# Metaformer of four attention blocks and five mixture-of-experts blocks

A Trainium2 kernel in raw Bass, and a series of changes to it. Each change is traced through the code, then its result is given.

The kernel walks `BLOCKS`, and every engine runs its own stream ordered by counting semaphores. In an attention block PE computes the scores of six head pairs into banks alternating between (6, 7) and (0, 1), DVE takes row maxima, ACT writes the exponentials into `probs[:, p % 2]`, and DVE and Pool scale that slot in place by `rinv`. PE then transposes `probs` into banks 2 and 3, ACT and DVE copy the result to `pT[:, p % 3]`, and PE sums the values of two pairs into one `B_O` bank, which ACT copies to `oT`. A PE transpose is a matmul, and the Trainium skill's page "TensorE: Matmul & The Clock Gate" states that matmuls complete in program order, so an increment on the last of a PE series covers the whole series. `PAIRS` is 6, `GROUPS` is 3 and `TT` is 2, so each pair adds 4 to `exp_ready` and 2 to `s_psum`, `nmax_ready` and `rinv_ready`.

## The inputs

The reference program's inputs, by name, type and shape:

~~~text
x: float32 [1, 16, 16, 192]
L0_conv_wq: float32 [12, 16, 192]
L0_conv_bq: float32 [12, 16]
L0_conv_wk: float32 [12, 16, 192]
L0_conv_bk: float32 [12, 16]
L0_conv_wv: float32 [12, 16, 192]
L0_conv_bv: float32 [12, 16]
L0_conv_rel_pos_h: float32 [31, 16]
L0_conv_rel_pos_w: float32 [31, 16]
L0_conv_proj_w: float32 [192, 192]
L0_conv_proj_b: float32 [192]
L0_ffn_Wg: float32 [192, 8]
L0_ffn_W1: float32 [8, 192, 768]
L0_ffn_b1: float32 [8, 768]
L0_ffn_W2: float32 [8, 768, 192]
L0_ffn_b2: float32 [8, 192]
L1_conv_qkv_w: float32 [192, 576]
L1_conv_qkv_b: float32 [576]
L1_conv_proj_w: float32 [192, 192]
L1_conv_proj_b: float32 [192]
L1_conv_rel_pos_h: float32 [63, 16]
L1_conv_rel_pos_w: float32 [63, 16]
L1_ffn_Wr: float32 [192, 8]
L1_ffn_br: float32 [8]
L1_ffn_Wfc: float32 [8, 192, 768]
L1_ffn_bfc: float32 [8, 768]
L1_ffn_Wproj: float32 [8, 768, 192]
L1_ffn_bproj: float32 [8, 192]
L2_conv_qkv_w: float32 [192, 576]
L2_conv_qkv_b: float32 [576]
L2_conv_proj_w: float32 [192, 192]
L2_conv_proj_b: float32 [192]
L2_conv_rel_pos_h: float32 [63, 16]
L2_conv_rel_pos_w: float32 [63, 16]
L2_ffn_ln1_w: float32 [192]
L2_ffn_ln2_w: float32 [192]
L2_ffn_c_attn_w: float32 [576, 192]
L2_ffn_c_proj_w: float32 [192, 192]
L2_ffn_w_g: float32 [8, 192]
L2_ffn_c_fc: float32 [8, 192, 768]
L2_ffn_c_proj_e: float32 [8, 768, 192]
L3_conv_gate_w: float32 [8, 192]
L3_conv_w1: float32 [8, 768, 192]
L3_conv_b1: float32 [8, 768]
L3_conv_w2: float32 [8, 192, 768]
L3_conv_b2: float32 [8, 192]
L3_conv_ws1: float32 [768, 192]
L3_conv_bs1: float32 [768]
L3_conv_ws2: float32 [192, 768]
L3_conv_bs2: float32 [192]
L3_ffn_Wg_s: float32 [1, 192, 384]
L3_ffn_Wu_s: float32 [1, 192, 384]
L3_ffn_Wd_s: float32 [1, 384, 192]
L3_ffn_Wg_r: float32 [8, 192, 384]
L3_ffn_Wu_r: float32 [8, 192, 384]
L3_ffn_Wd_r: float32 [8, 384, 192]
L3_ffn_W_router: float32 [192, 8]
L3_ffn_expert_bias: float32 [8]
~~~

## The kernel

This version passes the check below. Parts that the changes do not touch are left out, as marked.

~~~python
from contextlib import ExitStack
import concourse.bass as bass
from concourse import mybir
F32 = mybir.dt.float32
F32R = mybir.dt.float32r
U32 = mybir.dt.uint32
ALU = mybir.AluOpType
ACT = mybir.ActivationFunctionType
AX = mybir.AxisListType
P = 128
SIDE = 16
T = SIDE * SIDE
TT = T // P
C = 192
KC = 2
CH = C // KC
CR = C - P
NH = 12
HD = C // NH
SLOT = 64
PAIRS = NH // 2
GROUPS = NH // 4
REL = 2 * SIDE - 1
RELS = 2 * REL
RELW = RELS * NH
RELH = RELW // KC
E = 8
HB = 3
SB = 2
SC = 2 * SB
CAP = 64
NEG = -3.0e38
CONST = {}
# ... lines 34 to 38 left out
CONST_W = _at
ATTN = (dict(rel=True, eps=1e-6), dict(rel=True, eps=1e-6), dict(rel=True, eps=1e-6), dict(rel=False, eps=1e-5))
MOE = (
# ... lines 42 to 47 left out
BASE = [sum(m["n"] for m in MOE[:i] if not m["cap"]) for i in range(len(MOE) + 1)]
EP = E // 2
SHIFT = (0, 0, 0, 0, 1)
USED = ((0, 0), (4, 4), (8, 8), (9, 9), (14, 13))
FUNC = {"relu": ACT.Relu, "gelu_tanh": ACT.Gelu_apprx_tanh, "gelu": ACT.Gelu, "glu": ACT.Silu}
BLOCKS = (("attn", 0), ("moe", 0), ("attn", 1), ("moe", 1), ("attn", 2), ("attn", 3), ("moe", 2), ("moe", 3), ("moe", 4))
LN_WEIGHT = {("attn", 3): 0, ("moe", 2): 1}
def metaformer_kernel(nc, a, out):
    ctx = ExitStack()
    with ctx:
        def sb(name, shape, dt=F32):
            return ctx.enter_context(nc.sbuf_tensor(name, shape, dt))
        def sem(name):
            return ctx.enter_context(nc.semaphore(name))
# ... lines 62 to 135 left out
        scratch = nc.dram_tensor("rel_scratch", [3, T, RELW], F32, kind="Internal").ap()
        bank = [ctx.enter_context(nc.psum_tensor(f"bank{i}", [P, 512], F32)) for i in range(8)]
        B_QT0, B_QK, B_REL, B_V = (0, 2), (1, 2), (3, 4, 5, 6), 7
        B_KT, B_QT = (0, 1, 2), (3, 4, 5)
        B_S, B_PT, B_O, B_PROJ = ((6, 7), (0, 1)), (2, 3), (4, 5, 4), (6, 7)
        B_H, B_Y, B_R, B_B2 = (0, 1, 2), (3, 4), 5, 6
        B_LN, B_WARM = (7, 6), 0
        B_XD, B_HP, B_HT, B_YP, B_SUM = (0, 1), ((0, 1), (2, 3)), (5, 6), 7, 4
# ... lines 144 to 186 left out
        def w1_cols(w, b):
            w = w[:, :] if len(w.shape) == 2 else w[:, :, :].rearrange("p k n -> p (k n)")
            return w.rearrange("p (k n) -> p k n", k=KC)[:, :, b * 2 * P:(b + 1) * 2 * P]
        def ln_bank(t, rows):
            return bank[B_LN[t]][0:rows, 0:KC * P].rearrange("p (k n) -> p k n", k=KC)
        def keys_of(n, t):
            return (t + 1) * P if n == 3 else T
        def scores_bank(p, h):
            return bank[B_S[p % 2][h]][:, :].rearrange("p (t k) -> p t k", t=TT)
        def head_rows(h):
            return slice(h * SLOT, (h + 1) * SLOT)
        def kT_copies(n, by_act):
            return 3 + (2 if by_act else 1) * n
        def looped(m):
            return (MOE[m]["n"] - 1) // 2
        def split_count(m):
            return m + 1 if m < 2 else m
        def rel_ap(i, t, along):
            step_h, step_w = SIDE * RELW, RELW
            if along == 0:
                first_at, step_h = t * (SIDE // TT) * NH, step_h + NH
            else:
                first_at, step_w = REL * NH, step_w + NH
            return bass.AP(scratch.tensor, i * T * RELW + t * P * RELW + first_at,
                           [[step_h, SIDE // TT], [step_w, SIDE], [1, SIDE * NH]])
        def sides(n):
            return 1 if n == 0 else 2
        def rel_copies(n, t):
            return sum(TT * sides(i) for i in range(n)) + (t + 1) * sides(n)
        def kw_bank(i, row):
            return bank[B_REL[i]][row:row + SIDE, 0:3 * P].rearrange("p (a k) -> p a k", a=3)
        def kw_rows(i, head):
            row = head * SLOT + HD + SIDE
            return kT[row:row + SIDE, 3 * (i // 2):3 * (i // 2) + 3, (i % 2) * P:(i % 2 + 1) * P]
        block = ctx.enter_context(nc.Block())
        @block.sync
        def _(sp):
            def load_expert(m, j, i):
# ... lines 225 to 231 left out
                elif s in (6, 7):
                    sp.wait_ge(s_psum, len(ATTN) * PAIRS * TT)
                elif m == 3 and first:
                    sp.wait_ge(yp_psum, 1)
# ... lines 236 to 244 left out
            def load_attn(i):
                if i:
                    sp.dma_start(wqkv[:, i], a[f"A{i}_wqkv"]).then_inc(aw_in[i], 16)
                if ATTN[i]["rel"]:
                    sp.dma_start(bq_col[:, i], a[f"A{i}_bq"]).then_inc(aw_in[i], 16)
                    sp.dma_start(reltab[:, i], a[f"A{i}_reltab"]).then_inc(aw_in[i], 16)
                    sp.dma_start(bqkv[:, i], a[f"A{i}_bqkv"].partition_broadcast(P)).then_inc(aw_in[i], 16)
                    sp.dma_start(bproj[:, i], a[f"A{i}_bproj"].partition_broadcast(P)).then_inc(aw_in[i], 16)
                sp.dma_start(wproj[:, i], a[f"A{i}_wproj"]).then_inc(aw_in[i], 16)
            def load_small(m):
                sp.dma_start(wr[0:a[f"M{m}_wr"].shape[0], m], a[f"M{m}_wr"]).then_inc(mw_in[m], 16)
                if MOE[m]["rbias"]:
                    for t in range(TT):
                        sp.dma_start(rbias[:, m // 4, t], a[f"M{m}_rbias"].partition_broadcast(P)).then_inc(mw_in[m], 16)
                if MOE[m]["b"]:
                    n = MOE[m]["n"]
                    k = (0, 1, None, 2)[m]
                    sp.dma_start(b1[:, k, 0:n * 2 * HB], a[f"M{m}_b1"]).then_inc(mw_in[m], 16)
                    sp.dma_start(b2[0:n, k], a[f"M{m}_b2"]).then_inc(mw_in[m], 16)
            sp.dma_start(x[:, :, :], a["x"].rearrange("(t p) c -> p t c", p=P)).then_inc(x_in, 16)
            sp.dma_start(ident, a["consts"][:, CONST["ident"]]).then_inc(ident_in, 16)
            sp.dma_start(wqkv[:, 0], a["A0_wqkv"]).then_inc(wqkv0_in, 16)
            load_attn(0)
# ... lines 268 to 313 left out
        def _(pool):
            def ln(n):
                pool.wait_ge(var_ready, n + 1)
                pool.tensor_tensor(rstd[:, :], var_eps[:, :], minus_half[:, :], ALU.pow).then_inc(rstd_ready, 1)
# ... lines 318 to 322 left out
            pool.memset(k_st[:, :, :, :], 0.0).then_inc(pool_ready, 1)
            pool.memset(v_st[:, :, :, :], 0.0).then_inc(pool_ready, 1)
            pool.memset(kT[:, :, :], 0.0).then_inc(pool_ready, 1)
            pool.memset(gates[:, :, E:E + 1], 1.0).then_inc(pool_ready, 1)
# ... lines 327 to 335 left out
            def attn(n):
                if not ATTN[n]["rel"]:
                    pool.wait_ge(qT_psum, 3 * n)
                    pool.memset(q_st[:, :, :, HD:HD + 2 * SIDE], 0.0).then_inc(q_clear, 1)
                for p in range(PAIRS):
                    g = n * PAIRS + p
                    for h in range(1 if p == 0 else 0, 2):
                        pool.wait_ge(rinv_ready, 2 * g + h + 1)
                        pr = probs[:, p % 2, h]
                        pool.tensor_tensor(pr, pr, rinv[:, p % 2, h].unsqueeze(2).broadcast_to([P, TT, T]), ALU.mult).then_inc(p_ready, 1)
            def split(m, j, i):
                s = (i + SHIFT[m]) % 2
# ... lines 348 to 394 left out
        def _(act):
# ... lines 396 to 411 left out
            def attn(n):
# ... lines 413 to 434 left out
                def exps(p):
                    for h in range(2):
                        act.wait_ge(nmax_ready, 2 * (n * PAIRS + p) + h + 1)
                        for t in range(TT):
                            act.activation(probs[:, p % 2, h, t, 0:keys_of(n, t)], scores_bank(p, h)[:, t, 0:keys_of(n, t)], ACT.Exp,
                                           bias=nmax[:, p % 2, h, t:t + 1],
                                           accum_out=rsum[:, p % 2, h, t:t + 1]).then_inc(exp_ready, 1)
                def outputs(g):
                    act.wait_ge(o_psum, n * GROUPS + g + 1)
                    act.activation(oT[:, g, :], bank[B_O[g]][:, 0:T], ACT.Copy).then_inc(o_ready, 1)
                exps(0)
                exps(1)
                for p in range(PAIRS):
                    act.wait_ge(pT_psum, n * PAIRS + p + 1)
                    act.activation(pT[:, p % 3, 0].rearrange("p h t -> p (h t)"), bank[B_PT[0]][:, :], ACT.Copy).then_inc(pT_act, 1)
                    if p + 2 < PAIRS:
                        exps(p + 2)
                    if p and p % 2 == 0:
                        outputs(p // 2 - 1)
                outputs(GROUPS - 1)
            def split(m, j, i, b):
                s = (i + SHIFT[m]) % 2
                if b == 0:
                    act.wait_ge(w1_in[s], 16 * (j + USED[m][s] + 1))
                act.activation(w1_cols(w1_hi, b), w1_cols(w1[s], b), ACT.Copy).then_inc(w1_hi_ready, 1)
            def places():
                act.wait_ge(xd_psum, 1)
                act.activation(xdT[:, 0], bank[B_XD[0]][0:CH, :], ACT.Copy, scale=lnw[:, 1, 0:1]).then_inc(xd_act, 1)
                def gelu(ep):
                    for b in range(2):
                        act.wait_ge(hp_psum, 2 * ep + b + 1)
                        if ep and b:
                            act.wait_ge(hpT_psum, 2 * ep)
                        act.activation(hplace[:, b * 384:(b + 1) * 384], bank[B_HP[ep % 2][b]][:, 0:384], ACT.Gelu)\
                            .then_inc(hp_ready, 1)
                gelu(0)
                act.wait_ge(combT_psum, 2)
                act.activation(combT[:, 2:4, :].rearrange("p a t -> p (a t)"), bank[B_HT[1]][:, :], ACT.Copy).then_inc(combT_act, 1)
                for ep in range(EP):
                    act.wait_ge(hpT_psum, 2 * ep + 1)
                    act.activation(hplaceT[:, 0:384], bank[B_HT[0]][:, 0:384], ACT.Copy).then_inc(hpT_act, 1)
                    if ep + 1 < EP:
                        gelu(ep + 1)
            def moe(m, k):
                cfg = MOE[m]
                def logit_exps():
                    act.wait_ge(negm_ready, m + 1)
                    for t in range(TT):
                        act.activation(expl[:, t, :], logits[:, t, :], ACT.Exp, bias=nmax_l[:, t:t + 1]).then_inc(expl_ready, 1)
                if cfg["b"]:
                    act.wait_ge(mw_in[m], {0: 48, 1: 80, 3: 48}[m])
                def expert(j, i, last=False):
                    g = BASE[m] + i
                    for b in range(HB):
# ... lines 489 to 494 left out
                        else:
# ... lines 496 to 500 left out
                            ins.then_inc(h_ready, 1)
                        if not cfg["split2"] and not last:
                            split(m, j + i, 1 - i, b)
                    for b in range(HB if cfg["split2"] and not last else 0):
                        split(m, j + i, 1 - i, b)
                if cfg["cap"]:
# ... lines 507 to 524 left out
            for kind, n in BLOCKS:
                if kind == "moe" and n != 2:
                    for b in range(HB):
                        split(n, 0, 0, b)
# ... lines 529 to 535 left out
        def _(pe):
            def x_transposed(k, n):
                wide = P if BLOCKS[k][0] == "moe" and BLOCKS[k][1] != 2 else CH
                stay_warm(9 if BLOCKS[k] == ("attn", 3) else 5)
                if k == 0:
                    pe.wait_ge(ident_in, 16)
                for t in range(TT):
                    pe.wait_ge(xn_ready, 2 * n + t + 1)
                    for c in range(KC):
                        ins = pe.transpose(bank[B_LN[t]][0:wide, c * P:(c + 1) * P], xn[:, t, c * wide:(c + 1) * wide], ident)
                    ins.then_inc(xT_psum, 1)
                stay_warm(2 if BLOCKS[k][0] == "moe" else 1)
            def stay_warm(times, b=B_WARM):
                for _ in range(times):
                    pe.matmul(bank[b][:, 0:T], warm[:, 0:P], warm[:, :], start=True, stop=True)
            def attn(n, k):
# ... lines 552 to 563 left out
                def values(*tiles):
                    for t in tiles:
                        for c in range(KC):
                            ins = pe.matmul(bank[B_V][:, t * C:(t + 1) * C], xT[0:CH, c, t * P:(t + 1) * P],
                                            wqkv[:, n, c, 2 * C:3 * C], start=(c == 0), stop=(c == KC - 1))
                        ins.then_inc(v_psum, 1)
# ... lines 570 to 582 left out
                        ins = pe.matmul(bank[B_QK[t]][:, 0:2 * C], xT[0:CH, c, t * P:(t + 1) * P], wqkv[:, n, c, 0:2 * C],
                                        start=(c == 0), stop=(c == KC - 1))
                    ins.then_inc(qk_psum, 1)
                if not ATTN[n]["rel"]:
                    values(0, 1)
                if n == 0:
                    pe.wait_ge(rel_dve, TT)
                    pe.wait_ge(rel_act, TT)
                    for i in range(4):
                        half, key_rows = i // 2, range(i % 2 * (SIDE // 2), (i % 2 + 1) * (SIDE // 2))
                        for kh in key_rows:
                            tokens = qTs[:, half, :].rearrange("p (h w) -> p w h", w=SIDE)[:, kh, :]
                            offsets = reltab[:, 0, (REL + SIDE - 1 - kh) * NH // 2:(REL + 2 * SIDE - 1 - kh) * NH // 2]\
                                .rearrange("p (r a h) -> p h r a", r=SIDE, h=2)
                            for head in range(2):
                                row = head * SLOT + HD + SIDE
                                at = (kh - key_rows[0]) * SIDE
                                ins = pe.matmul(kw_bank(i, row)[:, :, at:at + SIDE].rearrange("p a k -> p k a"), tokens,
                                                offsets[:, head], start=True, stop=True)
                        ins.then_inc(kw_psum, 1)
                if n == 0:
                    pe.wait_ge(kst_ready, 2 * TT)
                pe.wait_ge(k_ready, TT * (n + 1))
                for b in range(3):
                    if b == 1:
                        pe.wait_ge(q_ready, TT * (n + 1))
                    for p in range(2):
                        for t in range(TT):
                            h = 2 * (2 * b + p)
                            ins = pe.transpose(bank[B_KT[b]][:, p * T + t * P:p * T + (t + 1) * P],
                                               k_st[:, t, h:h + 2, :].rearrange("p h s -> p (h s)"), ident)
                    ins.then_inc(kT_psum, 1)
                pe.wait_ge(v_ready, n + 1)
                stay_warm(3 if n < 3 else 0, B_V)
                if n == 0:
                    pe.wait_ge(kw_act, 4)
                    pe.wait_ge(kw_dve, 4)
                if ATTN[n]["rel"]:
                    pe.wait_ge(q_rel_ready, rel_copies(n, TT - 1))
                else:
                    pe.wait_ge(q_clear, 1)
                for b in range(3):
                    for p in range(2):
                        for t in range(TT):
                            h = 2 * (2 * b + p)
                            ins = pe.transpose(bank[B_QT[b]][:, p * T + t * P:p * T + (t + 1) * P],
                                               q_st[:, t, h:h + 2, :].rearrange("p h s -> p (h s)"), ident)
                    ins.then_inc(qT_psum, 1)
                def scores(p):
                    if p == 0:
                        pe.wait_ge(kT_act, kT_copies(n, True))
                        pe.wait_ge(kT_dve, kT_copies(n, False))
                        pe.wait_ge(qT_act, 2 * n + 1)
                    if p == 2:
                        pe.wait_ge(qT_dve, n + 1)
                    if p == 4:
                        pe.wait_ge(qT_act, 2 * n + 2)
                    for t in range(TT):
                        for h in range(2):
                            ins = pe.matmul(scores_bank(p, h)[:, t, 0:keys_of(n, t)], qT[head_rows(h), p, t * P:(t + 1) * P],
                                            kT[head_rows(h), p, 0:keys_of(n, t)], start=True, stop=True)
                            if t == TT - 1:
                                ins.then_inc(s_psum, 1)
                def project(g):
                    pe.wait_ge(o_ready, GROUPS * n + g + 1)
                    for t in range(TT):
                        ins = pe.matmul(bank[B_PROJ[t]][:, 0:C], oT[:, g, t * P:(t + 1) * P], wproj[:, n, g, :],
                                        start=(g == 0), stop=(g == GROUPS - 1))
                        if g == GROUPS - 1:
                            ins.then_inc(proj_psum, 1)
                scores(0)
                scores(1)
                def probs_transposed(p):
                    if p:
                        pe.wait_ge(pT_act, n * PAIRS + p)
                        pe.wait_ge(pT_dve, n * PAIRS + p)
                    for h in range(2):
                        if p == 0 and h == 0:
                            pe.wait_ge(p_ready_dve, n + 1)
                        else:
                            pe.wait_ge(p_ready, (2 * PAIRS - 1) * n + 2 * p + h)
                        for t in range(TT):
                            for kt in range(keys_of(n, t) // P):
                                ins = pe.transpose(bank[B_PT[kt]][:, h * T + t * P:h * T + (t + 1) * P],
                                                   probs[:, p % 2, h, t, kt * P:(kt + 1) * P], ident)
                    ins.then_inc(pT_psum, 1)
                def values_summed(g):
                    pe.wait_ge(pT_act, n * PAIRS + 2 * g + 2)
                    pe.wait_ge(pT_dve, n * PAIRS + 2 * g + 2)
                    if g == 2:
                        pe.wait_ge(o_ready, GROUPS * n + 1)
                    for kt in range(TT):
                        first_q = kt * P if n == 3 else 0
                        for head in range(4):
                            ins = pe.matmul(bank[B_O[g]][32 * head:32 * (head + 1), first_q:T], v_st[:, kt, 4 * g + head, :],
                                            pT[:, (2 * g + head // 2) % 3, kt, head % 2, first_q:T], start=(kt == 0),
                                            stop=(kt == TT - 1), skip_group_check=(n == 3))
                    ins.then_inc(o_psum, 1)
                pe.wait_ge(qT_dve, n + 1)
                stay_warm(2 if n == 3 else 1, B_PT[0])
                for p in range(PAIRS):
                    if p == 0:
                        probs_transposed(0)
                        scores(2)
                        pe.wait_ge(qT_act, 2 * n + 2)
                        continue
                    if p + 2 < PAIRS:
                        pe.wait_ge(p_ready, (2 * PAIRS - 1) * n + 2 * p + 1)
                        scores(p + 2)
                    probs_transposed(p)
                    if p % 2 == 0:
                        values_summed(p // 2 - 1)
                    if p == PAIRS - 2:
                        project(0)
                    if p == PAIRS - 1:
                        project(1)
                values_summed(GROUPS - 1)
                project(GROUPS - 1)
            def places():
                stay_warm(5)
                pe.wait_ge(sel_ready, 1)
                earlier, ones = consts[:, CONST["earlier"]], consts[:, CONST["ones"]]
                pe.matmul(bank[B_R][:, 64:64 + E], earlier, sel[:, 0, :], start=True, stop=True)
                pe.matmul(bank[B_R][:, 64 + E:64 + 2 * E], ones, sel[:, 0, :], start=True, stop=False)
                pe.matmul(bank[B_R][:, 64 + E:64 + 2 * E], earlier, sel[:, 1, :], start=False, stop=True)\
                    .then_inc(pos_psum, 1)
                stay_warm(2)
                for t in range(TT):
                    pe.wait_ge(disp_ready, t + 1)
                    for c in range(KC):
                        ins = pe.matmul(bank[B_XD[c]][0:CH, :], xn[:, t, c * CH:(c + 1) * CH], disp[:, t],
                                        start=(t == 0), stop=(t == TT - 1))
                ins.then_inc(xd_psum, 1)
                def up(ep):
                    for ab in range(2):
                        s = 2 * ep + ab
                        times = (USED[2][s] if s < 2 else 0) + 1
                        pe.wait_ge(w1_in[s], 16 * times)
                        pe.wait_ge(w2_in[s], 16 * times)
                    for b in range(2):
                        for c in range(KC):
                            for ab in range(2):
                                e = 2 * ep + ab
                                ins = pe.matmul(bank[B_HP[ep % 2][b]][ab * CAP:(ab + 1) * CAP, 0:384],
                                                xdT[:, c, e * CAP:(e + 1) * CAP],
                                                w1[e][0:CH, c * 768 + b * 384:c * 768 + (b + 1) * 384],
                                                start=(c == 0), stop=(c == KC - 1))
                        ins.then_inc(hp_psum, 1)
                def add(ep):
                    pe.wait_ge(yp_ready, ep + 1)
                    if ep == 0:
                        pe.wait_ge(combT_act, 1)
                        pe.wait_ge(combT_dve, 1)
                    for t in range(TT):
                        ins = pe.matmul(bank[B_SUM][:, t * C:(t + 1) * C], combT[:, ep, t * P:(t + 1) * P], yplace[:, :],
                                        start=(ep == 0 and t == 0), stop=(ep == EP - 1), skip_group_check=True)
                    if ep == EP - 1:
                        ins.then_inc(sum_psum, 1)
# ... lines 741 to 745 left out
                for b in range(2):
                    for p in range(2):
                        for t in range(TT):
                            ep = 2 * b + p
                            ins = pe.transpose(bank[B_HT[b]][:, p * T + t * P:p * T + (t + 1) * P],
                                               comb[:, t, ep * P:(ep + 1) * P], ident)
                    ins.then_inc(combT_psum, 1)
                for ep in range(EP):
                    if ep + 1 < EP:
                        up(ep + 1)
                    for b in range(2):
                        pe.wait_ge(hp_ready, 2 * ep + b + 1)
                        if ep == 0 and b == 0:
                            pe.wait_ge(combT_dve, 1)
                        if ep == 0 and b == 1:
                            pe.wait_ge(combT_act, 1)
                        for c in range(HB):
                            ins = pe.transpose(bank[B_HT[b]][:, c * P:(c + 1) * P],
                                               hplace[:, (b * HB + c) * P:(b * HB + c + 1) * P], ident)
                        ins.then_inc(hpT_psum, 1)
                    if ep:
# ... lines 767 to 779 left out
            def moe(m, k):
                cfg = MOE[m]
                pe.wait_ge(mw_in[m], {0: 48, 1: 80, 2: 32, 3: 48, 4: 48}[m])
                def router():
                    pe.wait_ge(xT_act, k + 1)
                    pe.wait_ge(xT_dve, k + 1)
                    for t in range(TT):
                        for c in range(KC):
                            rows = CH if cfg["cap"] else (P, CR)[c]
                            ins = pe.matmul(bank[B_R][:, t * E:(t + 1) * E], xT[0:rows, c, t * P:(t + 1) * P],
                                            wr[0:rows, m, c, :], start=(c == 0), stop=(c == KC - 1))
                    ins.then_inc(r_psum, 1)
                def expert(j, i, last=False):
                    g = BASE[m] + i
                    s = (i + SHIFT[m]) % 2
                    glu = cfg["act"] == "glu"
                    very_first = isinstance(j, int) and j == 0 and i == 0
                    if very_first:
                        pe.wait_ge(xT_lo_ready, TT * split_count(m))
                    for b in range(HB):
                        if very_first and b == 1:
                            router()
                        pe.wait_ge(w1_lo_ready, 3 * (2 * j + g) + b + 1)
# ... lines 803 to 815 left out
                    def whole(c, t):
                        ins = pe.matmul(bank[B_Y[t]][:, 0:C], hid[:, c, t * P:(t + 1) * P], w2[s][:, c * C:(c + 1) * C],
                                        start=(c == 0), stop=(c == nc2 - 1), skip_group_check=cfg["split2"])
                        if c == nc2 - 1:
                            ins.then_inc(y_psum, 1)
                    def halves(c, t):
                        tok = slice(t * P, (t + 1) * P)
                        out = bank[B_Y[t]]
                        if last:
                            for part in range(2):
                                pe.matmul(out[:, 0:C], hid_hi[:, c, tok], w2_hl[:, c, part], start=False, stop=False, skip_group_check=True)
                        else:
                            pe.matmul(out[:, 0:2 * C], hid_hi[:, c, tok], w2_hl[:, c].rearrange("p a n -> p (a n)"),
                                      start=False, stop=(c == SC - 1), skip_group_check=True)
                        ins = pe.matmul(out[:, 0:C], hid_lo[:, c, tok], w2_hl[:, c, 0], start=False, stop=(c == SC - 1),
                                        skip_group_check=True)
                        if c == SC - 1:
                            ins.then_inc(y_psum, 1)
                        if c == 1 and t == TT - 1:
                            ins.then_inc(w2_used, 1)
                    def wait_whole(c):
                        if glu:
                            pe.wait_ge(glu_ready, 3 * (2 * j + g - BASE[4]) + c + 1)
                        elif c % 2 == 0:
                            pe.wait_ge(h_ready, 3 * (2 * j + g) + c // 2 + 1)
                    def wait_halves(c):
                        if c % 2 == 0:
                            pe.wait_ge(hid_lo_ready, SB * (2 * j + g) + c // 2 + 1)
                            pe.wait_ge(w2_lo_ready, SB * (2 * j + g) + c // 2 + 1)
# ... lines 845 to 849 left out
                    for c in range(0 if glu else together):
                        wait_halves(c)
                        for t in range(TT):
                            halves(c, t)
                    for t in range(TT if last and not glu else 0):
                        for c in range(together, SC):
                            if t == 0:
# ... lines 857 to 864 left out
                if cfg["b"]:
                    pe.wait_ge(gates_ready, m + 1)
                    for t in range(TT):
                        ins = pe.transpose(bank[B_R][0:n, T + t * P:T + (t + 1) * P], gates[:, t, 0:n], ident)
                    ins.then_inc(gT_psum, 1)
                with pe.Fori(1, looped(m)) as j:
# ... lines 871 to 890 left out
        def _(dve):
            own = [0]
            def then(ins):
                own[0] += 1
                ins.then_inc(dve_own, 1)
            def settle():
                dve.wait_ge(dve_own, own[0])
# ... lines 898 to 917 left out
            def x_transposed(k, weight):
                kind, n = BLOCKS[k]
                split_too = kind == "moe" and not MOE[n]["cap"]
                rows = P if split_too else CH
                for t in range(TT if split_too else 0):
# ... lines 923 to 934 left out
            def attn(n):
# ... lines 936 to 948 left out
                def values():
                    dve.wait_ge(v_psum, TT * (n + 1))
                    for t in range(TT):
                        vp = bank[B_V][:, t * C:(t + 1) * C].rearrange(heads, h=NH)
                        if ATTN[n]["rel"]:
                            ins = dve.tensor_tensor(v_st[:, t, :, 0:HD], vp, bqkv[:, n, 2 * C:3 * C].rearrange(heads, h=NH), ALU.add)
                        else:
                            ins = dve.tensor_copy(v_st[:, t, :, 0:HD], vp)
                    ins.then_inc(v_ready, 1)
                if ATTN[n]["rel"]:
# ... lines 959 to 996 left out
                        dve.tensor_copy(q_st[:, t, :, HD + along * SIDE:HD + (along + 1) * SIDE],
                                        rel[:, t, along].rearrange("p r n -> p n r")).then_inc(q_rel_ready, 1)
                if ATTN[n]["rel"]:
                    for t in range(TT):
                        then(dve.tensor_tensor(xb[:, t, :], src[:, t, :], bproj[:, n, :], ALU.add))
                dve.wait_ge(qT_psum, 3 * n + 2)
                dve.tensor_copy(qT[:, 2:4, :].rearrange("p a t -> p (a t)"), bank[B_QT[1]][:, :]).then_inc(qT_dve, 1)
                def row_max(p, *heads):
                    for h in heads or range(2):
                        dve.wait_ge(s_psum, 2 * (n * PAIRS + p) + h + 1)
                        if n == 3:
                            mask = consts[:, CONST["causal"]].unsqueeze(1).broadcast_to([P, TT, P])
                            own_keys = bank[B_S[p % 2][h]][:, 0:TT * (T - P) + TT * P].rearrange("p (a k) -> p a k", k=P)[:, 0:4:3]
                            then(dve.tensor_tensor(own_keys, own_keys, mask, ALU.add))
                            settle()
                            for t in range(TT):
                                ins = dve.tensor_reduce(nmax[:, p % 2, h, t:t + 1], scores_bank(p, h)[:, t, 0:keys_of(n, t)], AX.X,
                                                        ALU.max, negate=True)
                            ins.then_inc(nmax_ready, 1)
                        else:
                            dve.tensor_reduce(nmax[:, p % 2, h, :], scores_bank(p, h), AX.X, ALU.max, negate=True).then_inc(nmax_ready, 1)
                def recip(p, h):
                    dve.wait_ge(exp_ready, 4 * (n * PAIRS + p) + 2 * (h + 1))
                    dve.reciprocal(rinv[:, p % 2, h], rsum[:, p % 2, h]).then_inc(rinv_ready, 1)
                row_max(0)
                row_max(1, 0)
                recip(0, 0)
                dve.wait_ge(rinv_ready, 2 * n * PAIRS + 1)
                pr = probs[:, 0, 0]
                dve.tensor_tensor(pr, pr, rinv[:, 0, 0].unsqueeze(2).broadcast_to([P, TT, T]), ALU.mult).then_inc(p_ready_dve, 1)
                recip(0, 1)
                row_max(1, 1)
                for p in range(PAIRS):
                    if p + 1 < PAIRS:
                        for h in range(2):
                            recip(p + 1, h)
                    if p and p + 2 < PAIRS:
                        row_max(p + 2)
                    dve.wait_ge(pT_psum, n * PAIRS + p + 1)
                    first_q = P if n == 3 else 0
                    dve.tensor_copy(pT[:, p % 3, 1, :, first_q:T],
                                    bank[B_PT[1]][:, :].rearrange("p (h t) -> p h t", h=2)[:, :, first_q:T]).then_inc(pT_dve, 1)
                    if p == 0:
                        row_max(2)
                settle()
                at = []
                for t in range(TT):
                    dve.wait_ge(proj_psum, TT * n + t + 1)
                    then(dve.tensor_tensor((tln if n == 3 else x)[:, t], bank[B_PROJ[t]][:, 0:C], (tln if n == 3 else xb)[:, t], ALU.add))
                    at.append(own[0])
                return at
            def split(m, j, i, b):
                s = (i + SHIFT[m]) % 2
                dve.wait_ge(w1_hi_ready, 3 * (2 * j + BASE[m] + i) + b + 1)
                dve.tensor_tensor(w1_cols(w1_lo, b), w1_cols(w1[s], b), w1_cols(w1_hi, b).bitcast(F32), ALU.subtract)\
                    .then_inc(w1_lo_ready, 1)
            def moe(m):
                cfg = MOE[m]
                iota = consts[:, CONST["iota"]]
                dve.wait_ge(r_psum, m + 1)
                lp = bank[B_R][:, 0:TT * E].rearrange("p (t e) -> p t e", t=TT)
                if cfg["rbias"]:
                    dve.wait_ge(mw_in[m], {1: 80, 4: 48}[m])
                    then(dve.tensor_tensor(logits[:, :, :], lp, rbias[:, m // 4], ALU.add))
                else:
                    then(dve.tensor_copy(logits[:, :, :], lp))
                settle()
                for t in range(TT):
                    then(dve.max(top8[:, t, :], logits[:, t, :]))
                settle()
                dve.tensor_scalar(nmax_l[:, :], top8[:, :, 0], -1.0, None, ALU.mult).then_inc(negm_ready, 1)
# ... lines 1068 to 1075 left out
                for t in range(TT):
                    ins = dve.scalar_tensor_tensor(sel[:, t, :], iota, top_f[:, t, 1:2], first[:, t, :], ALU.is_equal, ALU.add)
                    if cfg["cap"] and t:
                        ins.then_inc(sel_ready, 1)
                    else:
# ... lines 1081 to 1109 left out
                def hidden(j, i, last=False):
                    for b in range(HB):
                        if cfg["act"] == "glu":
                            dve.wait_ge(silu_ready, 3 * (2 * j + i) + b + 1)
                            dve.tensor_tensor(hid[:, b, :], silu_g[:, b, :], bank[B_H[b]][:, T:2 * T], ALU.mult)\
                                .then_inc(glu_ready, 1)
                        if cfg["split2"] and b >= HB - SB:
                            part = b - (HB - SB)
                            sb2 = 2 * part
# ... lines 1119 to 1121 left out
                            dve.tensor_tensor(hid_lo[:, sb2:sb2 + 2, :], hid[:, 2 * b:2 * b + 2, :],
                                              hid_hi[:, sb2:sb2 + 2, :].bitcast(F32), ALU.subtract).then_inc(hid_lo_ready, 1)
                        if not cfg["split2"] and not last:
                            split(m, j + i, 1 - i, b)
                    for b in range(HB if cfg["split2"] and not last else 0):
                        split(m, j + i, 1 - i, b)
                def add(j, i, last=False):
                    g = BASE[m] + i
                    def low(t):
                        dve.wait_ge(y_psum, 2 * (2 * j + g) + t + 1)
                        dve.scalar_tensor_tensor(x[:, t, :], bank[B_Y[t]][:, C:2 * C], gates[:, t, bass.ds(2 * j + i, 1)],
                                                 x[:, t, :], ALU.mult, ALU.add).then_inc(acc_part, 1)
                    def high(t):
                        dve.wait_ge(y_psum, 2 * (2 * j + g) + t + 1)
                        if cfg["split2"] and not last:
                            dve.wait_ge(acc_part, 2 * (2 * j + g - (split_count(m) - 1)) + t + 1)
                        dve.scalar_tensor_tensor(x[:, t, :], bank[B_Y[t]][:, 0:C], gates[:, t, bass.ds(2 * j + i, 1)],
                                                 x[:, t, :], ALU.mult, ALU.add).then_inc(acc_done, 1)
                    if last:
                        for t in range(TT):
                            high(t)
                            if t < TT - 1 and m < len(MOE) - 1:
                                dve.wait_ge(acc_done, 2 * (BASE[m + 1] - 1) + t + 1)
                                then(dve.bn_stats(stats[:, t, :], x[:, t, :]))
# ... lines 1146 to 1189 left out
            for k, (kind, n) in enumerate(BLOCKS):
# ... lines 1191 to 1201 left out
                x_transposed(k, LN_WEIGHT.get((kind, n)))
                for b in range(1, HB if kind == "moe" and n != 2 else 1):
                    split(n, 0, 0, b)
                at = (attn if kind == "attn" else moe)(n)
                from_t = TT - 1 if kind == "moe" and n != 2 else 0
def _layout(i):
    import numpy as np
    def rows(w):
        return np.ascontiguousarray(w.reshape(KC, CH, -1).transpose(1, 0, 2))
    def heads_padded(w):
        p = np.zeros((GROUPS, 4, 32, w.shape[1]), w.dtype)
        p[:, :, :HD] = w.reshape(GROUPS, 4, HD, -1)
        return np.ascontiguousarray(p.reshape(GROUPS, P, -1).transpose(1, 0, 2))
    def rel_table(th, tw, n):
        t = np.zeros((NH // KC, HD, RELS, NH // KC), th.dtype)
        tw = tw[:REL]
        both = np.concatenate([th[:REL], tw if n else tw[::-1]], 0).T
        for h in range(NH // KC):
            t[h, :, :, h] = both
        return np.ascontiguousarray(t.reshape(CH, RELH))
    def rows_twice(w):
        return np.ascontiguousarray(np.stack([w[:P], np.concatenate([w[P:], w[P:]], 0)], 1))
    def up_twice(w):
        return np.stack([rows_twice(v).reshape(P, -1) for v in w], 0)
    def up(w):
        return np.ascontiguousarray(w.reshape(w.shape[0], KC, CH, -1).transpose(0, 2, 1, 3).reshape(w.shape[0], CH, -1))
    def down(w):
        n = w.shape[0]
        return np.ascontiguousarray(w.reshape(n, -1, P, C).transpose(0, 2, 1, 3).reshape(n, P, -1))
    def cols(b):
        return np.ascontiguousarray(b.reshape(b.shape[0], -1, P).transpose(2, 0, 1).reshape(P, -1))
# ... lines 1233 to 1278 left out
def kernel(**inputs):
# ... lines 1280 to 1285 left out
    for name, v in _layout({k: _np.asarray(v) for k, v in inputs.items()}).items():
        v = _np.ascontiguousarray(v)
        arrays[f"in_{name}_dram"] = v
        args[name] = nc.dram_tensor(f"in_{name}_dram", v.shape, _mybir.dt.from_np(v.dtype), kind="ExternalInput").ap()
    out = nc.dram_tensor("out_dram", (T, C), F32, kind="ExternalOutput").ap()
# ... lines 1291 to 1294 left out
~~~

## The check

Each version is built for the chip and then run in the instruction-level simulator with its race detector on. The run must end, and the outputs must be finite and agree with the reference within bounds. A version can fail by a data race (a PSUM bank conflict among them), a semaphore race, a deadlock, NaN or inf, wrong values, a read of memory that it has not written, or a refusal by the build. The simulator fills memory that was never written with NaN and refuses most reads of bytes that still belong to an earlier tile.

## Change 1, to the kernel above

~~~diff
--- before.py
+++ after.py
@@ -657,10 +657,7 @@
                         pe.wait_ge(pT_act, n * PAIRS + p)
                         pe.wait_ge(pT_dve, n * PAIRS + p)
                     for h in range(2):
-                        if p == 0 and h == 0:
-                            pe.wait_ge(p_ready_dve, n + 1)
-                        else:
-                            pe.wait_ge(p_ready, (2 * PAIRS - 1) * n + 2 * p + h)
+                        pe.wait_ge(exp_ready, 4 * (n * PAIRS + p) + 2 * (h + 1))
                         for t in range(TT):
                             for kt in range(keys_of(n, t) // P):
                                 ins = pe.transpose(bank[B_PT[kt]][:, h * T + t * P:h * T + (t + 1) * P],
~~~

The change makes `probs_transposed` wait on `exp_ready` for each head instead of on `p_ready_dve` and `p_ready`. Two things are to be checked: whether the in-place multiply of `probs` by `rinv` is complete before the PE transposes read that slice, and whether `exps(p + 2)` rewrites `probs[:, p % 2]` only after every earlier access to that slot has finished.

In block 0 ACT fills `probs[:, 0, 0]` with two activations, which bring `exp_ready` to 2. `recip(0, 0)` on DVE waits for that 2, raises `rinv_ready` to 1, and DVE then rewrites the slice in place with `dve.tensor_tensor(pr, pr, rinv[:, 0, 0]...`. The new PE wait for pair 0, head 0 is `4 * 0 + 2 * 1`, also 2. One event therefore releases both the four transposes that read `probs[:, 0, 0, t, ...]` and the chain to the DVE write. DVE's latest wait on PE is `s_psum` at 3 in `row_max(1, 0)`, reached by `scores(1)` before those transposes, and no PE line waits on `p_ready_dve` any more. Write and read of the slice are unordered, and PE can transpose unscaled values.

`exps(2)` waits for `pT_psum` at 1, which covers all PE reads of slot 0. Pool's scaling of `probs[:, 0, 1]` only raises `p_ready` to 1, and nothing waits on that before `exps(2)` rewrites the slice: a second race. It comes later, because `exps(2)` needs `scores(2)`, issued behind pair 0's transposes.

Verdict: it fails with a data race.

Result: the version failed with a data race.

~~~text
RaceCondition: Single-core race (core 0)
WRITE(probs) without proper synchronization with prior op READ(probs) which is PE instruction #127, but this WRITE is only synchronized with PE instructions through #124.
Prior Instruction I-1886 :  PE Matmult wait:S[exp_ready]>=2 out=[dt.float32@bank2_set:[[512, 128], [1, 128]]] in=[dt.float32@consts_set:[[680, 128], [1, 128]], dt.float32@probs_set:[[2048, 128], [1, 128]]] start_tensor_calc=True stop_tensor_calc=True is_transpose=True tile_size=(128, 128) tile_position=(0, 0) 
Current Instruction I-4449 : DVE TensorTensor wait:S[rinv_ready]>=1 out=[dt.float32@probs_set:[[2048, 128], [1, 512]]] in=[dt.float32@probs_set:[[2048, 128], [1, 512]], dt.float32@rinv_set:[[8, 128], [1, 2], [0, 256]]] op=AluOpType.mult  update:S[probs_ready_dve]++1
~~~

## Change 2, to the kernel above

~~~diff
--- before.py
+++ after.py
@@ -613,7 +613,7 @@
                                                k_st[:, t, h:h + 2, :].rearrange("p h s -> p (h s)"), ident)
                     ins.then_inc(kT_psum, 1)
                 pe.wait_ge(v_ready, n + 1)
-                stay_warm(3 if n < 3 else 0, B_V)
+                stay_warm((3, 6, 7, 0)[n], B_V)
                 if n == 0:
                     pe.wait_ge(kw_act, 4)
                     pe.wait_ge(kw_dve, 4)
@@ -687,7 +687,7 @@
                         pe.wait_ge(qT_act, 2 * n + 2)
                         continue
                     if p + 2 < PAIRS:
-                        pe.wait_ge(p_ready, (2 * PAIRS - 1) * n + 2 * p + 1)
+                        pe.wait_ge(exp_ready, 4 * (n * PAIRS + p + 1))
                         scores(p + 2)
                     probs_transposed(p)
                     if p % 2 == 0:
@@ -1027,11 +1027,11 @@
                 recip(0, 1)
                 row_max(1, 1)
                 for p in range(PAIRS):
-                    if p + 1 < PAIRS:
-                        for h in range(2):
+                    for h in range(2):
+                        if p and p + 2 < PAIRS:
+                            row_max(p + 2, h)
+                        if p + 1 < PAIRS:
                             recip(p + 1, h)
-                    if p and p + 2 < PAIRS:
-                        row_max(p + 2)
                     dve.wait_ge(pT_psum, n * PAIRS + p + 1)
                     first_q = P if n == 3 else 0
                     dve.tensor_copy(pT[:, p % 3, 1, :, first_q:T],
~~~

The change alters the `stay_warm` counts on `B_V`, gates the loop's `scores(p + 2)` on `exp_ready` instead of `p_ready`, and interleaves `row_max` with `recip` per head on DVE. Two things are to be checked: whether the waits among `s_psum`, `nmax_ready` and `exp_ready` form no cycle, and whether `scores_bank(p, h)` has been fully read before `scores(p + 2)` overwrites it.

In its iteration `p`, DVE now runs `row_max(p + 2, h)` ahead of `recip(p + 1, h)`. That maximum waits on `s_psum` from `scores(p + 2)`, which PE issues once it has passed `probs_transposed(p - 1)` and `exp_ready` is `4 * (n * PAIRS + p + 1)`, the end of `exps(p)`. The waits of `probs_transposed(p - 1)`, and of a `values_summed` behind it, rest on `recip(p - 1, h)` and on the `pT` copies of pair `p - 2`, which DVE and ACT run in iteration `p - 2` or before. `exps(p)` needs `row_max(p)`, which DVE ran in its prelude for `p` of 1 and in iteration `p - 2` otherwise, and for `p` of 2 or more also PE's transposes of pair `p - 2`. `recip(p + 1, h)` needs `exps(p + 1)`, whose maxima come from DVE iteration `p - 1`. Every dependence points to an earlier iteration, so no circle closes.

`scores(p + 2)` reuses the two banks of `scores(p)`. Their readers are `row_max(p)` and the four activations of `exps(p)`. The count demands all four, and each head's activations waited on `nmax_ready` from that head's maximum, so both readers are done.

The 6 and 7 warm matmuls on bank 7 stand behind `pe.wait_ge(v_ready, n + 1)`, and the next contents, `scores(0)` head 1, are written by PE itself.

Verdict: it passes the check.

Result: the version passed the check.

## Change 3, to the kernel above

This one passes the check and is taken as given; a later change starts from it.

~~~diff
--- before.py
+++ after.py
@@ -613,7 +613,7 @@
                                                k_st[:, t, h:h + 2, :].rearrange("p h s -> p (h s)"), ident)
                     ins.then_inc(kT_psum, 1)
                 pe.wait_ge(v_ready, n + 1)
-                stay_warm(3 if n < 3 else 0, B_V)
+                stay_warm((3, 6, 7, 0)[n], B_V)
                 if n == 0:
                     pe.wait_ge(kw_act, 4)
                     pe.wait_ge(kw_dve, 4)
@@ -637,6 +637,8 @@
                         pe.wait_ge(qT_dve, n + 1)
                     if p == 4:
                         pe.wait_ge(qT_act, 2 * n + 2)
+                    if p >= 2:
+                        pe.wait_ge(exp_ready, 4 * (n * PAIRS + p - 1))
                     for t in range(TT):
                         for h in range(2):
                             ins = pe.matmul(scores_bank(p, h)[:, t, 0:keys_of(n, t)], qT[head_rows(h), p, t * P:(t + 1) * P],
~~~

## Change 4, to the kernel above

~~~diff
--- before.py
+++ after.py
@@ -656,27 +656,28 @@
                     if p:
                         pe.wait_ge(pT_act, n * PAIRS + p)
                         pe.wait_ge(pT_dve, n * PAIRS + p)
-                    for h in range(2):
-                        if p == 0 and h == 0:
+                    for t in range(TT):
+                        if p == 0 and t == 0:
                             pe.wait_ge(p_ready_dve, n + 1)
                         else:
-                            pe.wait_ge(p_ready, (2 * PAIRS - 1) * n + 2 * p + h)
-                        for t in range(TT):
+                            pe.wait_ge(p_ready, (TT * PAIRS - 1) * n + TT * p + t)
+                        for h in range(2):
                             for kt in range(keys_of(n, t) // P):
                                 ins = pe.transpose(bank[B_PT[kt]][:, h * T + t * P:h * T + (t + 1) * P],
-                                                   probs[:, p % 2, h, t, kt * P:(kt + 1) * P], ident)
+                                                   probs[:, p % 2, t, h, kt * P:(kt + 1) * P], ident)
                     ins.then_inc(pT_psum, 1)
-                def values_summed(g):
-                    pe.wait_ge(pT_act, n * PAIRS + 2 * g + 2)
-                    pe.wait_ge(pT_dve, n * PAIRS + 2 * g + 2)
-                    if g == 2:
+                def values_summed(p):
+                    pe.wait_ge(pT_act, n * PAIRS + p + 1)
+                    pe.wait_ge(pT_dve, n * PAIRS + p + 1)
+                    if p == 4:
                         pe.wait_ge(o_ready, GROUPS * n + 1)
                     for kt in range(TT):
-                        first_q = kt * P if n == 3 else 0
-                        for head in range(4):
-                            ins = pe.matmul(bank[B_O[g]][32 * head:32 * (head + 1), first_q:T], v_st[:, kt, 4 * g + head, :],
-                                            pT[:, (2 * g + head // 2) % 3, kt, head % 2, first_q:T], start=(kt == 0),
-                                            stop=(kt == TT - 1), skip_group_check=(n == 3))
+                        for h in range(2):
+                            row = 32 * ((2 * p + h) % 4)
+                            first_q = kt * P if n == 3 else 0
+                            ins = pe.matmul(bank[B_O[p // 2]][row:row + 32, first_q:T], v_st[:, kt, 2 * p + h, :],
+                                            pT[:, p % 2, kt, h, first_q:T], start=(kt == 0), stop=(kt == TT - 1),
+                                            skip_group_check=(n == 3))
                     ins.then_inc(o_psum, 1)
                 pe.wait_ge(qT_dve, n + 1)
                 stay_warm(2 if n == 3 else 1, B_PT[0])
@@ -687,16 +688,13 @@
                         pe.wait_ge(qT_act, 2 * n + 2)
                         continue
                     if p + 2 < PAIRS:
-                        pe.wait_ge(p_ready, (2 * PAIRS - 1) * n + 2 * p + 1)
+                        pe.wait_ge(p_ready, (TT * PAIRS - 1) * n + TT * p + 1)
                         scores(p + 2)
                     probs_transposed(p)
-                    if p % 2 == 0:
-                        values_summed(p // 2 - 1)
-                    if p == PAIRS - 2:
-                        project(0)
-                    if p == PAIRS - 1:
-                        project(1)
-                values_summed(GROUPS - 1)
+                    values_summed(p - 1)
+                    if p + 2 >= PAIRS:
+                        project(p + 2 - PAIRS)
+                values_summed(PAIRS - 1)
                 project(GROUPS - 1)
             def places():
                 stay_warm(5)
~~~

The change rewrites the PE side to index `probs` and wait on `p_ready` by `t` before `h`, and to run `values_summed` per pair with `pT` slots taken modulo 2. Two things are to be checked: whether the `probs` and `pT` slices PE reads are those the other engines write, and whether `o_psum` counts still tell `outputs` that a whole group in `B_O` is summed.

ACT writes `probs[:, p % 2, h, t, ...]` and Pool scales by head, while PE now reads `probs[:, p % 2, t, h, ...]`, so the place for head 0, tile 1 receives head 1, tile 0. ACT and DVE fill `pT[:, p % 3]`, while PE reads slot `p % 2`: equal for pairs 0 and 1, slot 0 instead of 2 at pair 2. Both are faults, but the swapped numbers show only when outputs are compared, and the slot first differs in PE iteration 3.

`o_psum` now rises once per pair, six times a block, yet `outputs(g)` still waits for `n * GROUPS + g + 1`. In block 0 `values_summed(0)` brings it to 1 with only rows 0 to 63 of bank 4 summed. In PE iteration 2 the transposes raise `pT_psum` to 3, and `values_summed(1)` follows, writing rows 64 to 127. ACT passes `pT_psum` at 3, runs `exps(4)`, finds `o_psum` at 1 and reads all 128 partitions of bank 4. Nothing orders that read against those writes. The Trainium skill's page "PSUM — Partial Sum Buffer" says such a meeting in one bank and quadrant is an error that corrupts the read.

Verdict: it fails with a data race.

Result: the version failed with a data race.

~~~text
PsumBankConflict: PSUM bank conflict (core 0): Activation READ(bank4) and the earlier PE WRITE(bank4) both use PSUM bank 4, partitions 64-95, and nothing orders them: the earlier instruction is PE instruction #169 and engine Activation is only synchronized with PE instructions through #166. Two engines may not access one 2048-byte PSUM bank within the same 32-partition quadrant at the same time, reads included and whether or not their bytes overlap (here partitions 64-95 on PE and 0-127 on Activation): the bank is one single-ported RAM per partition and the hardware does not arbitrate. On trn2 the NEFF runs to completion and NRT reports TRAINIUM_NC_ERROR_TYPE_PSUM_COLLISION (NRT_EXEC_COMPLETED_WITH_ERR, code 1004), a colliding read can return corrupted data and a colliding Activation or DVE write is mostly dropped; measured for every pairing of a PE write, an Activation read or write and a DVE read or write in one block, clean across quadrants and across banks. Order the two with a semaphore wait, or put them on different banks. (neuron-cc's scheduler fences such pairs, in a pass concourse does not run; Tile serializes the accesses to each PSUM bank.)
[cut]
~~~

## Change 5, on top of change 3

~~~diff
--- before.py
+++ after.py
@@ -637,8 +637,6 @@
                         pe.wait_ge(qT_dve, n + 1)
                     if p == 4:
                         pe.wait_ge(qT_act, 2 * n + 2)
-                    if p >= 2:
-                        pe.wait_ge(exp_ready, 4 * (n * PAIRS + p - 1))
                     for t in range(TT):
                         for h in range(2):
                             ins = pe.matmul(scores_bank(p, h)[:, t, 0:keys_of(n, t)], qT[head_rows(h), p, t * P:(t + 1) * P],
@@ -689,7 +687,7 @@
                         pe.wait_ge(qT_act, 2 * n + 2)
                         continue
                     if p + 2 < PAIRS:
-                        pe.wait_ge(p_ready, (2 * PAIRS - 1) * n + 2 * p + 1)
+                        pe.wait_ge(exp_ready, 4 * (n * PAIRS + p + 1))
                         scores(p + 2)
                     probs_transposed(p)
                     if p % 2 == 0:
~~~

The change removes the `exp_ready` wait inside `scores` and replaces the `p_ready` wait before the loop's `scores(p + 2)` with one on `exp_ready`. Two things are to be checked: whether `scores(2)`, called in the `p == 0` branch, is still ordered after `exps(0)` has read its banks, and whether `4 * (n * PAIRS + p + 1)` covers every reader of the banks that later `scores(p + 2)` calls overwrite.

In the `p == 0` branch `probs_transposed(0)` stands before `scores(2)`. Its first wait, `p_ready_dve` at `n + 1`, follows DVE's scaling, which needs `recip(0, 0)` and so `exp_ready` at `4 * n * PAIRS + 2`. Its second, `p_ready` at `11 * n + 1`, follows Pool's scaling of head 1, which needs `recip(0, 1)` and so `4 * n * PAIRS + 4`. All four activations of `exps(0)` have therefore read banks 6 and 7 before PE goes on to `scores(2)`, and `row_max(0)` preceded them through `nmax_ready`.

For `p` of 1 to 3, `scores(p + 2)` overwrites the banks of pair `p`. The count `4 * (n * PAIRS + p + 1)` needs two heads times two tiles of every pair through `p`. Each head's activations waited for its own `nmax_ready`, so the maximum, and in block 3 the mask addition settled before it, is complete too. ACT and DVE are the only readers.

Dropping `p_ready` here does not free `probs` early: `exps(p + 2)` waits for `pT_psum` at `n * PAIRS + p + 1`, and those transposes still wait for `p_ready` on both heads.

Verdict: it passes the check.

Result: the version passed the check.

## Change 6, on top of change 2

~~~diff
--- before.py
+++ after.py
@@ -613,7 +613,7 @@
                                                k_st[:, t, h:h + 2, :].rearrange("p h s -> p (h s)"), ident)
                     ins.then_inc(kT_psum, 1)
                 pe.wait_ge(v_ready, n + 1)
-                stay_warm((3, 6, 7, 0)[n], B_V)
+                stay_warm(3 if n < 3 else 0, B_V)
                 if n == 0:
                     pe.wait_ge(kw_act, 4)
                     pe.wait_ge(kw_dve, 4)
@@ -687,7 +687,7 @@
                         pe.wait_ge(qT_act, 2 * n + 2)
                         continue
                     if p + 2 < PAIRS:
-                        pe.wait_ge(exp_ready, 4 * (n * PAIRS + p + 1))
+                        pe.wait_ge(p_ready, (2 * PAIRS - 1) * n + 2 * p + 1)
                         scores(p + 2)
                     probs_transposed(p)
                     if p % 2 == 0:
~~~

The change restores the earlier `stay_warm` counts and the `p_ready` wait before `scores(p + 2)`, and keeps the per-head interleaving of `row_max` and `recip` on DVE. Two things are to be checked: whether the `recip` calls that `p_ready` depends on precede the `row_max(p + 2, h)` that needs those scores, and whether that `p_ready` count implies `exps(p)` has finished reading `scores_bank(p, h)`.

Before `scores(p + 2)` PE waits for `p_ready` at `11 * n + 2 * p + 1`, Pool's scaling of pair `p`, head 1. Pool waits there for `rinv_ready` at `2 * (n * PAIRS + p) + 2`, raised by `recip(p, 1)`. DVE runs that call in its iteration `p - 1`, while the `row_max(p + 2, h)` that needs those scores is in iteration `p`. Inside iteration `p - 1` the only maxima ahead of a `recip(p, h)` are those of pair `p + 1`, present from `p` of 2 on; their scores were gated by pair `p - 1`, whose `recip` calls are one iteration earlier still. The chain only runs backwards, so no engine waits for work queued behind its own wait.

`recip(p, 1)` waits for `exp_ready` at `4 * (n * PAIRS + p) + 4`, which needs all four activations of `exps(p)`. Each of these had waited for `nmax_ready` of its head, so `row_max(p)` is finished as well. The two banks have no reader left when `scores(p + 2)` writes them.

The warm matmuls, again 3, 3, 3 and 0, remain behind the `v_ready` wait.

Verdict: it passes the check.

Result: the version passed the check.

## Change 7, to the kernel above

~~~diff
--- before.py
+++ after.py
@@ -687,7 +687,7 @@
                         pe.wait_ge(qT_act, 2 * n + 2)
                         continue
                     if p + 2 < PAIRS:
-                        pe.wait_ge(p_ready, (2 * PAIRS - 1) * n + 2 * p + 1)
+                        pe.wait_ge(exp_ready, 4 * (n * PAIRS + p + 1))
                         scores(p + 2)
                     probs_transposed(p)
                     if p % 2 == 0:
~~~

The change replaces the `p_ready` wait before the loop's `scores(p + 2)` with a wait on `exp_ready`. Two things are to be checked: whether `4 * (n * PAIRS + p + 1)` implies that both `row_max(p)` and `exps(p)` have finished with the banks being overwritten, and whether `nmax`, `rinv` and `probs` slots at `p % 2` stay protected from reuse without that `p_ready` wait.

Pair `p` adds four to `exp_ready`: two heads, two tiles. The count `4 * (n * PAIRS + p + 1)` is reached only when every activation of `exps(p)` is complete, and each waited for `nmax_ready` at `2 * (n * PAIRS + p) + h + 1`, which `row_max(p)` raises on reading the same bank. Both readers of pair `p`'s banks are finished. The wait cannot hang: from PE, `exps(p)` and the `row_max(p)` it waits for need nothing later than `scores(p)` and, from `p` of 2, pair `p - 2`'s transposes, all issued earlier on PE.

`nmax[:, p % 2]` is rewritten by `row_max(p + 2)`, which waits on `s_psum` from `scores(p + 2)`, itself behind `exps(p)`, the slot's reader. `rinv[:, p % 2]` is rewritten by `recip(p + 2, h)` in DVE iteration `p + 1`, after DVE waited for `pT_psum` at `n * PAIRS + p + 1`. `exps(p + 2)`, which rewrites `probs[:, p % 2]`, waits on ACT for that same count. The count is raised by the last transpose of `probs_transposed(p)`, whose own waits on `p_ready_dve` or `p_ready` cover the scaling of both heads. All three slots stay guarded.

Verdict: it passes the check.

Result: the version passed the check.
